# A change to a kernel

A Trainium2 kernel in Tile for eight cores. Each change is traced through the code before it is run; then its result is given, and at the end why.

## The inputs

From the reference program:

~~~python
kernel_name = 'mk_adaln_d1_jaxref_r8_3ce4e8'
_drawn_inputs = setup_float32
def setup_float32(seed: int=0):
    np.random.seed(seed)
    _w = jnp.asarray
    def _L0_attn_setup():
        import jax, jax.numpy as jnp
        import numpy as np
        B, S, D = (4, 256, 128)
        H = 16
        HD = D // H
        key = jax.random.key(0)
        ks = jax.random.split(key, 5)
        x = jax.random.normal(ks[0], (B, S, D), dtype=jnp.float32)
        w_qkv = jax.random.normal(ks[1], (3 * D, D), dtype=jnp.float32) * (1.0 / np.sqrt(D))
        b_qkv = jax.random.normal(ks[2], (3 * D,), dtype=jnp.float32) * 0.01
        w_out = jax.random.normal(ks[3], (D, D), dtype=jnp.float32) * (1.0 / np.sqrt(D))
        b_out = jax.random.normal(ks[4], (D,), dtype=jnp.float32) * 0.01
        return {'x': x, 'w_qkv': w_qkv, 'b_qkv': b_qkv, 'w_out': w_out, 'b_out': b_out}
    _L0_attn_in = _L0_attn_setup()
    def _L0_ffn_setup():
        import jax, jax.numpy as jnp
        import numpy as np
        import math
        DMODEL = 128
        DFF = 512
        NUM_EXPERTS = 8
        TOPK = 2
        CAP_FACTOR = 1.25
        EPS = 1.1920929e-07
        def _trunc_normal(key, shape, fan_in, scale=1.0):
            std = scale * (1.0 / fan_in) ** 0.5
            return jax.random.truncated_normal(key, -2.0, 2.0, shape, jnp.float32) * std
        key = jax.random.key(0)
        ks = jax.random.split(key, 5)
        return {'x': jax.random.normal(ks[0], (2, 256, DMODEL), jnp.float32), 'router_weight': _trunc_normal(ks[1], (NUM_EXPERTS, DMODEL), DMODEL), 'ff_pre_act_weight': _trunc_normal(ks[2], (NUM_EXPERTS, DFF, DMODEL), DMODEL), 'gate_weight': _trunc_normal(ks[3], (NUM_EXPERTS, DFF, DMODEL), DMODEL), 'ff_post_act_weight': _trunc_normal(ks[4], (NUM_EXPERTS, DMODEL, DFF), DFF)}
    _L0_ffn_in = _L0_ffn_setup()
    _L0_c = _w((lambda *s: np.random.randn(*s).astype(np.float32) * 0.05)(4, 128))
    _L0_wmod = _w((lambda *s: np.random.randn(*s).astype(np.float32) * 0.05)(128, 6 * 128) * 128 ** (-0.5))
    _d = {'L0_attn_x': _L0_attn_in['x'], 'L0_attn_w_qkv': _L0_attn_in['w_qkv'], 'L0_attn_b_qkv': _L0_attn_in['b_qkv'], 'L0_attn_w_out': _L0_attn_in['w_out'], 'L0_attn_b_out': _L0_attn_in['b_out'], 'L0_ffn_router_weight': _L0_ffn_in['router_weight'], 'L0_ffn_ff_pre_act_weight': _L0_ffn_in['ff_pre_act_weight'], 'L0_ffn_gate_weight': _L0_ffn_in['gate_weight'], 'L0_ffn_ff_post_act_weight': _L0_ffn_in['ff_post_act_weight'], 'L0_c': _L0_c, 'L0_wmod': _L0_wmod}
    _x0 = _d['L0_attn_x']
    _d['L0_attn_x'] = jax.random.normal(jax.random.fold_in(jax.random.key(0), 1), (4, 1024, 128), dtype=_x0.dtype)
    del _x0
    return _d
def setup_float32(seed=0):
    import zlib
    import numpy as np
    out = dict(_drawn_inputs(seed))
    spreads = {}
    factors = {'L0_attn_b_qkv': 8.0, 'L0_attn_b_out': 8.0}
    for name, (base, spread) in spreads.items():
        noise = np.random.default_rng([zlib.crc32(name.encode()), seed]).standard_normal(out[name].shape)
        drawn = base * np.exp(spread * noise) if base else spread * noise
        out[name] = jnp.asarray(drawn.astype(out[name].dtype))
    for name, factor in factors.items():
        out[name] = (out[name] * factor).astype(out[name].dtype)
    return out
def setup_inputs():
    return {k: jnp.asarray(v).astype(jnp.bfloat16) for k, v in setup_float32(0).items()}
~~~

## The kernel

This version passes the check below. Parts that the changes do not touch are left out, as marked.

~~~python
import contextlib
import numpy as np
import ml_dtypes
import concourse.bass as bass
import concourse.tile as tile
from concourse import mybir
from concourse.kernels.custom_comms.mesh import tile_mesh_allgather_device
F32 = mybir.dt.float32
BF = mybir.dt.bfloat16
ALU = mybir.AluOpType
ACTF = mybir.ActivationFunctionType
AX = mybir.AxisListType
GROUPS = [list(range(8))]
ALLC = ("core_a", "core_b", "hbm")
NEG = -1.0e30
CAP = 64
def input_shard_spec():
    return {
        "L0_attn_x": (("core_a", "core_b"), None, None),
        "L0_c": (("core_a", "core_b"), None),
        "L0_ffn_ff_pre_act_weight": (ALLC, None, None),
        "L0_ffn_gate_weight": (ALLC, None, None),
        "L0_ffn_ff_post_act_weight": (ALLC, None, None),
    }
def _consts():
    ident = np.eye(128, dtype=np.float32)
    tri = np.triu(np.ones((128, 128), np.float32), 1)
    iota = np.tile(np.arange(1, CAP + 1, dtype=np.float32)[None, :], (128, 1))
# ... lines 29 to 46 left out
def _slow_consts():
# ... lines 48 to 53 left out
    lower = np.tile(np.tril(np.ones((8, 8), np.float32), -1).reshape(1, 64), (128, 1))
# ... lines 55 to 63 left out
def kernel(tc, ins, outs):
# ... lines 65 to 84 left out
    wd_d = nc.dram_tensor("wscratch", [128, 8, 32], F32)
    with (
        contextlib.ExitStack() as stack,
        tc.tile_pool(name="const", bufs=1) as cp,
        tc.tile_pool(name="work", bufs=2) as wp,
        tc.tile_pool(name="small", bufs=3) as sp,
        tc.tile_pool(name="pp", bufs=4) as ppool,
        tc.tile_pool(name="psS", bufs=2, space=bass.MemoryType.PSUM) as psS,
        tc.tile_pool(name="psG", bufs=1, space=bass.MemoryType.PSUM) as psG,
        tc.tile_pool(name="psY", bufs=1, space=bass.MemoryType.PSUM) as psY,
        tc.tile_pool(name="psM", bufs=1, space=bass.MemoryType.PSUM) as psM,
    ):
        dum = cp.tile([128, 1], F32, name="dum")
        half = cp.tile([128, 1], F32, name="half")
        xt = cp.tile([128, 8, 128], BF, name="xt")
        xn = x_d[0].rearrange("(j t) d -> t j d", t=128)
        cc_ = cp.tile([128, 1], BF, name="ccol")
        wmod = cp.tile([128, 768], BF, name="wmod")
        cs0 = cp.tile([128, 144], BF, name="cs0")
        cs1 = cp.tile([128, 320], BF, name="cs1")
        ident, hm16 = cs0[:, 0:128], cs0[:, 128:144]
        tri, iota1, ones = cs1[:, 0:128], cs1[:, 128:192], cs1[:, 192:320]
        wq_n = cp.tile([128, 3, 128], BF, name="wq_n")
        bq = cp.tile([128, 4], BF, name="bq")
        cper = cp.tile([128, 256], BF, name="cper")
        perm, mk128 = cper[:, 0:128], cper[:, 128:256]
        we_n = cp.tile([128, 3, 512], BF, name="we_n")
        xv2 = x_d[0].rearrange("(m q t) d -> t q m d", t=2, q=128)
        xo = cp.tile([128, 4, 128], BF, name="xo")
        wo_n = cp.tile([128, 128], BF, name="wo_n")
        rw_n = cp.tile([8, 128], BF, name="rw_n")
        V = cp.tile([128, 8, 16, 9], BF, name="V")
        mine = [cp.tile([128, 128], BF, name=f"mine{i}") for i in range(4)]
        every = [cp.tile([128, 8, 128], BF, name=f"every{i}") for i in range(4)]
        wmine = cp.tile([128, 1536], BF, name="wmine")
        wall = cp.tile([128, 8, 1536], BF, name="wall")
        mhalf = half[:]
        ok = cp.tile([128, 4, 40], BF, name="ok")
        stat = cp.tile([128, 16], BF, name="stat")
        statall = cp.tile([128, 8, 16], BF, name="statall")
        flag = cp.tile([128, 1], mybir.dt.int32, name="flag")
        cc = stack.enter_context(tc.collective(replica_groups=GROUPS, shared_outs=[wall[:], statall[:]] + [t[:] for t in every], sems=6))
        wsem, gsem, *osem = cc.sems
        ET = mybir.EngineType
# ... lines 129 to 134 left out
        wz = cp.tile([128, 512], BF, name="wz")
        nc.vector.memset(wz[:], 0.0)
        def warm(k, n=512):
            wt = psS.tile([128, 2, 512], F32, name="warm", tag="S")
            for _ in range(k):
                nc.tensor.matmul(wt[:, 0, 0:n], lhsT=wz[:, 0:128], rhs=wz[:, 0:n], start=True, stop=True, skip_group_check=True)
# ... lines 141 to 165 left out
        st = cp.tile([128, 8, 6], F32, name="st1")
        mv = cp.tile([128, 8, 2], F32, name="mv1")
        rstd = cp.tile([128, 8], F32, name="rstd1")
        ve = cp.tile([128, 8], F32, name="ve1")
        xh = cp.tile([128, 8, 128], BF, name="xh")
        hT = cp.tile([128, 8, 128], BF, name="hT")
        QT = cp.tile([128, 512], BF, name="QT")
        KT = cp.tile([128, 1024], BF, name="KT")
        Qb = cp.tile([128, 4, 16, 128], BF, name="Qb")
        wT = cp.tile([128, 3, 128], BF, name="wT")
        mod = cp.tile([128, 8], F32, name="mod")
        oc = cp.tile([128, 2], F32, name="oc")
        qb = cp.tile([128, 2], F32, name="qb")
        gg = cp.tile([128, 2], F32, name="gg")
        hm = cp.tile([128, 16, 128], BF, name="hm_x")
        def gg_chain():
            sgn = sp.tile([128, 2], F32, name="sgn")
            gv = mod[:, 2:6:3]
            nc.vector.tensor_scalar(sgn[:], gv, 0.0, 2.0, ALU.is_ge, ALU.mult)
            nc.vector.tensor_scalar(sgn[:], sgn[:], -1.0, None, ALU.add)
            nc.vector.tensor_tensor(gg[:], gv, sgn[:], ALU.mult)
            nc.vector.scalar_tensor_tensor(gg[:], gg[:], 0.25, sgn[:], ALU.max, ALU.mult)
        def ln_stats(a, b):
            for j in range(a, b):
                nc.vector.bn_stats(st[:, j], xt[:, j])
            for j in range(a, b):
                nc.vector.bn_aggr(mv[:, j], st[:, j])
            nc.vector.tensor_scalar(ve[:, a:b], mv[:, a:b, 1], 1e-5, None, ALU.add)
            nc.gpsimd.tensor_tensor(rstd[:, a:b], ve[:, a:b], mhalf.to_broadcast([128, b - a]), ALU.pow)
        def ln_xh(a, b):
            for j in range(a, b):
                nc.vector.tensor_scalar(xh[:, j], xt[:, j], mv[:, j, 0:1], rstd[:, j : j + 1], ALU.subtract, ALU.mult)
        def perm_mm(tp, a, b):
            for j in range(a, b):
                nc.tensor.matmul(tp[:, (j - a) * 128 : (j - a + 1) * 128], lhsT=xh[:, j], rhs=perm, start=True, stop=True, skip_group_check=True)
        def q_mm(ps, i):
            nc.tensor.matmul(ps[:, 0:128], lhsT=wT[:, 0], rhs=hT[:, 2 * i : 2 * i + 2, 0:64], start=True, stop=True, skip_group_check=True)
        def qb_mul(eng, i, a, b):
            eng.tensor_tensor(Qb[:, i, a:b], QT[:, i * 128 : (i + 1) * 128].unsqueeze(1).to_broadcast([128, b - a, 128]), hm[:, a:b], ALU.mult)
        def v_evac(eng, ps, a, b):
            o, n = V[:, a:b, :, 0:8], ps.rearrange("p (j h e) -> p j h e", j=b - a, h=16)
            if eng is nc.scalar:
                eng.activation(o, n, ACTF.Copy)
            else:
                eng.tensor_copy(o, n)
        th = sp.tile([128, 1], F32, name="cth")
        nc.scalar.activation(th[:], cc_[:], ACTF.Tanh, scale=0.5)
        ln_stats(0, 2)
        th2 = sp.tile([128, 1], F32, name="cth2")
        nc.vector.tensor_scalar(th2[:], th[:], 0.5, 0.5, ALU.mult, ALU.add)
        sc = sp.tile([128, 1], BF, name="csil")
        nc.vector.tensor_tensor(sc[:], th2[:], cc_[:], ALU.mult)
        modp = psM.tile([128, 512], F32, name="m", tag="m")
        tpw = psG.tile([128, 1024], BF, name="tpw", tag="g")
# ... lines 220 to 233 left out
        Pd = [cp.tile([128, 2, 512], BF, name=f"Pd{n}") for n in range(4)]
        P0 = [cp.tile([128, 2, 512], BF, name=f"P0{n}") for n in range(3)]
# ... lines 236 to 240 left out
        ps0 = psS.tile([128, 1024], F32, name="ps0", tag="S")
        ps1 = psS.tile([128, 1024], F32, name="ps1", tag="S")
# ... lines 243 to 260 left out
        woT = cp.tile([128, 136], BF, name="woT")
        rwT = woT[:, 128:136]
        dgs = cp.tile([128, 128], BF, name="dgs")
        gbb = cp.tile([128, 128], F32, name="gbb")
        rwo = cp.tile([128, 16], BF, name="rwo")
        cst = cp.tile([128, 8], F32, name="cst")
        def prep(a, b, tiles, late):
# ... lines 268 to 272 left out
            ps = psG.tile([128, 512], F32, name="psx", tag="g")
# ... lines 274 to 280 left out
            psv = psG.tile([128, 512], F32, name="psv", tag="p")
# ... lines 282 to 305 left out
        def pool_qb(tiles):
            for i in tiles:
                for z in range(4):
                    qb_mul(nc.gpsimd, i, 4 * z, 4 * z + 4)
                    yield 2, False, False
        def misc_setup():
            wo_s = cp.tile([128, 128], BF, name="wo_s")
            nc.vector.tensor_scalar(wo_s[:], wo_n[:], gg[:, 0:1], None, ALU.mult)
            dg = cp.tile([128, 128], BF, name="dg")
            nc.vector.tensor_scalar(dg[:], ident, gg[:, 1:2], None, ALU.mult)
            bog = sp.tile([128, 2], F32, name="bog")
            nc.vector.tensor_tensor(bog[:, 0:1], bq[:, 3:4], gg[:, 0:1], ALU.mult)
            yield 1, True, False
            tp = psM.tile([128, 1024], BF, name="m", tag="m")
# ... lines 320 to 325 left out
            bcp = psM.tile([128, 512], F32, name="m", tag="m")
            nc.tensor.matmul(bcp[:, 136:144], lhsT=ones, rhs=rwo[:, 8:16], start=True, stop=True, skip_group_check=True)
            nc.tensor.matmul(bcp[:, 0:128], lhsT=ones, rhs=dg[:], start=True, stop=True, skip_group_check=True)
            nc.tensor.matmul(bcp[:, 128:129], lhsT=woT[:, 0:128], rhs=bq[:, 2:3], start=True, stop=True, skip_group_check=True)
            yield 1, False, True
            nc.vector.tensor_tensor(bog[:, 1:2], bog[:, 0:1], bcp[:, 128:129], ALU.add)
            nc.vector.tensor_scalar(dgs[:], ident, bog[:, 1:2], None, ALU.mult)
            nc.vector.tensor_copy(gbb[:], bcp[:, 0:128])
            nc.vector.tensor_copy(cst[:], bcp[:, 136:144])
            yield 1, False, False
        def weights():
            for m in range(3):
                yield 0, True, False
                tp = psM.tile([128, 1024], BF, name="m", tag="m")
                for c in range(4):
                    nc.tensor.transpose(tp[:, c * 128 : (c + 1) * 128], we_n[:, m, c * 128 : (c + 1) * 128], ident)
                yield 1, False, True
                nc.scalar.activation(wmine[:, m * 512 : (m + 1) * 512], tp[:, 0:512], ACTF.Copy)
            yield 1, False, False
            cc.remote_dma_broadcast_einops(wall[:], wmine[:], remote_sem=wsem, repeat="R p f -> S p R f")
            cc.wait_inc(wsem, 16, acquire=[wall[:]], expected_ns=9000)
            yield 1, False, False
        ov = out_d.rearrange("b (m q h) d -> m q b (h d)", h=2, q=128)
        cnt = {"d": 0, "z": 0}
        mk = mk128.unsqueeze(1).to_broadcast([128, 2, 128])
        def tile_units(i):
            out = []
            if i == 0:
                for hh in range(4):
# ... lines 355 to 357 left out
                    for bk in range(2):
                        for s in range(2):
                            h = hh * 4 + bk * 2 + s
                            pieces.append((bk, s * 256 + 64, h, 1, 64, 64))
                            pieces.append((bk, s * 256 + 128, h, 0, 0, 128))
                    vw = lambda t: t[:].rearrange("p b (s c) -> p b s c", s=2)[:, :, :, 64:256]
                    ms = []
                    for bk in range(2):
                        ms.append((nc.vector, lambda t, bk=bk: t[:, bk].rearrange("p (s c) -> p s c", s=2)[:, :, 64:192], mk))
                    out.append((i, pieces, pt, vw, ms))
                return out
            if i == 1:
                segs = [([3, 2, 1, 0], 64, True)]
            elif i == 2:
                segs = [([0, 1, 2], 0, False), ([5, 4, 3], 64, True)]
            else:
                segs = [([0, 1, 2, 3], 0, False), ([7, 6, 5, 4], 64, True)]
            for hp in range(8):
                for js, off, dg_ in segs:
                    pieces = []
                    for bk in range(2):
                        h = hp * 2 + bk
                        col = off
                        for j in js:
                            w = 64 if j == 2 * i + 1 else 128
                            pieces.append((bk, col, h, j, 128 - w, w))
                            col += w
                    if dg_:
                        pt = Pd[cnt["d"] % 4]
                        cnt["d"] += 1
                        ms = [(nc.vector, lambda t: t[:, :, 64:192], mk)]
                    else:
                        pt = None
                        ms = []
                    vw = lambda t, off=off, col=col: t[:, :, off:col]
                    out.append((i, pieces, pt, vw, ms))
            return out
        ybank = None
        ffn = [0]
        def ydum(k):
            nc.tensor.matmul(ybank[:, 144 : 144 + k], lhsT=wz[:, 0:128], rhs=wz[:, 0:k], start=False, stop=True, skip_group_check=True)
        def emit_qk(u):
            i, pieces = u[0], u[1]
            S = psS.tile([128, 2, 512], F32, name="Sc", tag="S")
            nw = (256, 192, 192, 64)[i]
            if ybank is None:
                nc.tensor.matmul(S[:, 0, 0:nw], lhsT=wz[:, 0:128], rhs=wz[:, 0:nw], start=True, stop=True, skip_group_check=True)
            else:
                ydum(64 if ffn[0] else 352)
            for (bk, col, h, j, qo, w) in pieces:
                nc.tensor.matmul(
                    S[:, bk, col : col + w],
                    lhsT=KT[:, j * 128 : (j + 1) * 128],
                    rhs=Qb[:, i, h, qo : qo + w],
                    start=True, stop=True, skip_group_check=True,
                )
            return S
        def emit_exp(u, S):
            pt = u[2]
            if pt is None:
                pt = ppool.tile([128, 2, 512], BF, name="Pf")
            nc.scalar.activation(u[3](pt), u[3](S), ACTF.Exp)
            return pt
        def emit_mask(u, pt):
            for (eng, sl, m_) in u[4]:
                eng.tensor_tensor(sl(pt), sl(pt), m_, ALU.mult)
        def emit_pv(u, pt, y, first):
            for (bk, col, h, j, qo, w) in u[1]:
                nc.tensor.matmul(
                    y[:, h, :], lhsT=pt[:, bk, col + w - 128 : col + w], rhs=V[:, j, h, :],
                    start=first, stop=True, skip_group_check=True,
                )
                first = False
        def post(i, y):
            def mt(dt=F32):
                if i == 3:
                    z = psS.tile([128, 1024 if dt == F32 else 2048], dt, name="mS", tag="S")
                    return z
                return psM.tile([128, 512 if dt == F32 else 1024], dt, name="m", tag="m")
            hold = i < 3
            wm = warm
            if i == 3:
                rD = sp.tile([128, 16], F32, name="rD")
                nc.vector.reciprocal(rD[:], y[:, :, 8])
                yn = wp.tile([128, 16, 8], BF, name="yn")
                nc.vector.tensor_tensor(yn[:], y[:, :, 0:8], rD[:].unsqueeze(2).to_broadcast([128, 16, 8]), ALU.mult)
                while any(ln["g"] is misc for ln in lanes):
                    yield 1, False, False
                yield 0, False, False
                tp = mt(BF)
                nc.tensor.transpose(tp[:, 0:128], yn[:].rearrange("p a b -> p (a b)"), ident)
                wm(1)
                yT = wp.tile([128, 128], BF, name="yT")
                nc.vector.tensor_copy(yT[:], tp[:, 0:128])
                yield 1, False, False
                po = mt()
                nc.tensor.matmul(po[:, 0:128], lhsT=ones, rhs=dgs[:], start=True, stop=False)
                nc.tensor.matmul(po[:, 0:128], lhsT=yT[:], rhs=woT[:, 0:128], start=False, stop=True)
                wm(2)
                x1 = wp.tile([128, 128], F32, name="x1")
                nc.vector.tensor_tensor(x1[:], xo[:, i], po[:, 0:128], ALU.add)
                st2 = sp.tile([128, 6], F32, name="st2")
                nc.vector.bn_stats(st2[:], x1[:])
                mv2 = sp.tile([128, 2], F32, name="mv2")
                nc.vector.bn_aggr(mv2[:], st2[:])
                xc = wp.tile([128, 128], BF, name="xc")
                nc.vector.tensor_scalar(xc[:], x1[:], mv2[:, 0:1], None, ALU.subtract)
                ve2 = sp.tile([128, 1], F32, name="ve2")
                nc.vector.tensor_scalar(ve2[:], mv2[:, 1:2], 1e-5, None, ALU.add)
                rs = sp.tile([128, 1], F32, name="rs2")
                nc.gpsimd.tensor_tensor(rs[:], ve2[:], mhalf, ALU.pow)
                tp = mt(BF)
                nc.tensor.transpose(tp[:, 0:128], xc[:], ident)
                wm(1)
                yield 1, False, False
                xcT = wp.tile([128, 128], BF, name="xcT")
                nc.vector.tensor_copy(xcT[:], tp[:, 0:128])
                pl = mt()
                nc.tensor.matmul(pl[:, 0:8], lhsT=xcT[:], rhs=rwo[:, 0:8], start=True, stop=True)
                wm(1)
                xh2 = wp.tile([128, 128], BF, name="xh2")
                lg = sp.tile([128, 8], F32, name="lg3")
                nc.vector.scalar_tensor_tensor(lg[:], pl[:, 0:8], rs[:], cst[:], ALU.mult, ALU.add)
                pl = lg
                m8 = sp.tile([128, 8], F32, name="m8")
                nc.vector.max(m8[:], pl[:, 0:8])
                M = sp.tile([128, 8], BF, name="M")
                nc.vector.tensor_scalar(M[:], pl[:, 0:8], m8[:, 1:2], None, ALU.is_ge)
                nh = sp.tile([128, 1], F32, name="nh")
                nc.vector.tensor_scalar(nh[:], m8[:, 1:2], -0.5, None, ALU.mult)
                E1 = sp.tile([128, 8], F32, name="E1")
                nc.vector.tensor_scalar(E1[:], pl[:, 0:8], m8[:, 0:1], None, ALU.is_equal)
                nc.gpsimd.tensor_scalar(xh2[:], x1[:], mv2[:, 0:1], rs[:], ALU.subtract, ALU.mult)
                yield 1, False, False
                pp = mt()
                nc.tensor.matmul(pp[:, 0:8], lhsT=tri, rhs=M[:], start=True, stop=True)
                wm(2)
                T = sp.tile([128, 1], F32, name="T")
                nc.scalar.activation(T[:], m8[:, 0:1], ACTF.Tanh, bias=nh[:], scale=0.5)
                pm = sp.tile([128, 8], BF, name="pm")
                nc.vector.scalar_tensor_tensor(pm[:], pp[:, 0:8], 1.0, M[:], ALU.add, ALU.mult)
                P = wp.tile([128, 8, CAP], BF, name="P")
                nc.vector.tensor_tensor(P[:], pm[:].unsqueeze(2).to_broadcast([128, 8, CAP]), iota1.unsqueeze(1).to_broadcast([128, 8, CAP]), ALU.is_equal)
                yield 1, False, False
                pg = mt()
                nc.tensor.matmul(pg[:, 0:512], lhsT=xh2[:], rhs=P[:].rearrange("p a b -> p (a b)"), start=True, stop=True)
                wm(3)
                w2 = sp.tile([128, 1], F32, name="w2")
                nc.vector.tensor_scalar(w2[:], T[:], -0.5, 0.5, ALU.mult, ALU.add)
                A = sp.tile([128, 8], F32, name="A")
                nc.vector.tensor_scalar(A[:], E1[:], T[:], w2[:], ALU.mult, ALU.add)
                W = sp.tile([128, 8], BF, name="W")
                nc.vector.tensor_tensor(W[:], A[:], M[:], ALU.mult)
                Pw = wp.tile([128, 8, CAP], BF, name="Pw")
                nc.gpsimd.tensor_tensor(Pw[:], P[:], W[:].unsqueeze(2).to_broadcast([128, 8, CAP]), ALU.mult)
                hG = wp.tile([128, 8, CAP], BF, name="hG")
                nc.scalar.activation(hG[:].rearrange("p a b -> p (a b)"), pg[:, 0:512], ACTF.Identity, bias=mod[:, 3:4], scale=oc[:, 1:2])
                PT = wp.tile([128, 4, 128], BF, name="PT")
                def pw_t():
                    tp = mt(BF)
                    for kk in range(4):
                        nc.tensor.transpose(tp[:, kk * 128 : (kk + 1) * 128], Pw[:, 2 * kk : 2 * kk + 2].rearrange("p a b -> p (a b)"), ident)
                    nc.vector.tensor_copy(PT[:].rearrange("p a b -> p (a b)"), tp[:, 0:512])
                yield 1, False, False
            else:
                rD = sp.tile([128, 16], F32, name="rD")
                nc.vector.reciprocal(rD[:], y[:, :, 8])
                yn = wp.tile([128, 16, 8], BF, name="yn")
                nc.vector.tensor_tensor(yn[:], y[:, :, 0:8], rD[:].unsqueeze(2).to_broadcast([128, 16, 8]), ALU.mult)
                while any(ln["g"] is misc for ln in lanes):
                    yield 1, False, False
                yield 0, hold, False
                tp = mt(BF)
                nc.tensor.transpose(tp[:, 0:128], yn[:].rearrange("p a b -> p (a b)"), ident)
                yield 1, False, hold
                yT = wp.tile([128, 128], BF, name="yT")
                nc.vector.tensor_copy(yT[:], tp[:, 0:128])
                po = mt()
                nc.tensor.matmul(po[:, 0:128], lhsT=ones, rhs=dgs[:], start=True, stop=False)
                nc.tensor.matmul(po[:, 0:128], lhsT=yT[:], rhs=woT[:, 0:128], start=False, stop=True)
                yield 1, False, hold
                x1 = wp.tile([128, 128], F32, name="x1")
                nc.vector.tensor_tensor(x1[:], xo[:, i], po[:, 0:128], ALU.add)
                st2 = sp.tile([128, 6], F32, name="st2")
                nc.vector.bn_stats(st2[:], x1[:])
                mv2 = sp.tile([128, 2], F32, name="mv2")
                nc.vector.bn_aggr(mv2[:], st2[:])
                ve2 = sp.tile([128, 1], F32, name="ve2")
                nc.vector.tensor_scalar(ve2[:], mv2[:, 1:2], 1e-5, None, ALU.add)
                rs = sp.tile([128, 1], F32, name="rs2")
                nc.gpsimd.tensor_tensor(rs[:], ve2[:], mhalf, ALU.pow)
                yield 1, hold, False
                xh2 = wp.tile([128, 128], BF, name="xh2")
                nc.vector.tensor_scalar(xh2[:], x1[:], mv2[:, 0:1], rs[:], ALU.subtract, ALU.mult)
                tp = mt(BF)
                nc.tensor.transpose(tp[:, 0:128], xh2[:], ident)
                yield 1, False, hold
                h2T = wp.tile([128, 128], BF, name="h2T")
                nc.vector.tensor_scalar(h2T[:], tp[:, 0:128], oc[:, 1:2], mod[:, 3:4], ALU.mult, ALU.add)
                pl = mt()
                nc.tensor.matmul(pl[:, 0:8], lhsT=h2T[:], rhs=rwT, start=True, stop=True)
                yield 1, False, hold
                m8 = sp.tile([128, 8], F32, name="m8")
                nc.vector.max(m8[:], pl[:, 0:8])
                M = sp.tile([128, 8], BF, name="M")
                nc.vector.tensor_scalar(M[:], pl[:, 0:8], m8[:, 1:2], None, ALU.is_ge)
                nh = sp.tile([128, 1], F32, name="nh")
                nc.vector.tensor_scalar(nh[:], m8[:, 1:2], -0.5, None, ALU.mult)
                E1 = sp.tile([128, 8], F32, name="E1")
                nc.vector.tensor_scalar(E1[:], pl[:, 0:8], m8[:, 0:1], None, ALU.is_equal)
                pp = mt()
                nc.tensor.matmul(pp[:, 0:8], lhsT=tri, rhs=M[:], start=True, stop=True)
                yield 1, False, hold
                T = sp.tile([128, 1], F32, name="T")
                nc.scalar.activation(T[:], m8[:, 0:1], ACTF.Tanh, bias=nh[:], scale=0.5)
                pm = sp.tile([128, 8], BF, name="pm")
                nc.vector.scalar_tensor_tensor(pm[:], pp[:, 0:8], 1.0, M[:], ALU.add, ALU.mult)
                P = wp.tile([128, 8, CAP], BF, name="P")
                nc.vector.tensor_tensor(P[:], pm[:].unsqueeze(2).to_broadcast([128, 8, CAP]), iota1.unsqueeze(1).to_broadcast([128, 8, CAP]), ALU.is_equal)
                pg = mt()
                nc.tensor.matmul(pg[:, 0:512], lhsT=xh2[:], rhs=P[:].rearrange("p a b -> p (a b)"), start=True, stop=True)
                w2 = sp.tile([128, 1], F32, name="w2")
                nc.vector.tensor_scalar(w2[:], T[:], -0.5, 0.5, ALU.mult, ALU.add)
                A = sp.tile([128, 8], F32, name="A")
                nc.vector.tensor_scalar(A[:], E1[:], T[:], w2[:], ALU.mult, ALU.add)
                W = sp.tile([128, 8], BF, name="W")
                nc.vector.tensor_tensor(W[:], A[:], M[:], ALU.mult)
                Pw = wp.tile([128, 8, CAP], BF, name="Pw")
                nc.gpsimd.tensor_tensor(Pw[:], P[:], W[:].unsqueeze(2).to_broadcast([128, 8, CAP]), ALU.mult)
                yield 1, False, hold
                hG = wp.tile([128, 8, CAP], BF, name="hG")
                nc.scalar.activation(hG[:].rearrange("p a b -> p (a b)"), pg[:, 0:512], ACTF.Identity, bias=mod[:, 3:4], scale=oc[:, 1:2])
                tp = mt(BF)
                for kk in range(4):
                    nc.tensor.transpose(tp[:, kk * 128 : (kk + 1) * 128], Pw[:, 2 * kk : 2 * kk + 2].rearrange("p a b -> p (a b)"), ident)
                yield 1, False, hold
                PT = wp.tile([128, 4, 128], BF, name="PT")
                nc.vector.tensor_copy(PT[:].rearrange("p a b -> p (a b)"), tp[:, 0:512])
            nc.gpsimd.tensor_scalar(ok[:, i, 0:16], rD[:], 1e-30, None, ALU.is_ge)
            nc.gpsimd.tensor_scalar(ok[:, i, 16:32], rD[:], 1e25, None, ALU.is_le)
            nc.gpsimd.tensor_scalar(ok[:, i, 32:40], pm[:], float(CAP), None, ALU.is_le)
            nc.gpsimd.tensor_tensor(stat[:, 0:8], stat[:, 0:8], M[:], ALU.add)
            acts = []
            gps = {}
            ts = {}
            def gp_mm(k):
                if i == 3 and k == 2:
                    g_ = psG.tile([128, 512], F32, name="gg_", tag="g")
                    p_ = psG.tile([128, 512], F32, name="gp_", tag="p")
                    gps[k] = (g_[:], p_[:])
                elif i == 3:
                    gt = psS.tile([128, 2, 512], F32, name="gt", tag="S")
                    gps[k] = (gt[:, 0], gt[:, 1])
                else:
                    g_ = psM.tile([128, 512], F32, name="m", tag="m") if k % 2 else psG.tile([128, 512], F32, name="gg_", tag="g")
                    p_ = psG.tile([128, 512], F32, name="gp_", tag="p")
                    gps[k] = (g_[:], p_[:])
                for m in (0, 1):
                    for e in range(2):
                        for c in range(4):
                            o = (c * 2 + e) * CAP
                            nc.tensor.matmul(
                                gps[k][m][:, o : o + CAP],
                                lhsT=wall[:, 2 * k + e, m * 512 + c * 128 : m * 512 + (c + 1) * 128],
                                rhs=hG[:, 2 * k + e], start=True, stop=True, skip_group_check=True,
                            )
            def silu(k):
                t = wp.tile([128, 512], BF, name="tanh")
                a = wp.tile([128, 4, 2, CAP], BF, name=f"a{k}")
                acts.append(a)
                if tail[0]:
                    if i == 2:
                        v = wp.tile([128, 512], BF, name="v")
                        nc.scalar.activation(v[:], gps[k][1], ACTF.Copy)
                        nc.scalar.activation(t[:], gps[k][0], ACTF.Silu)
                        nc.gpsimd.tensor_tensor(a[:].rearrange("p a b c -> p (a b c)"), v[:], t[:], ALU.mult)
                        return
                    nc.scalar.activation(t[:], gps[k][0], ACTF.Silu)
                    nc.vector.tensor_tensor(a[:].rearrange("p a b c -> p (a b c)"), gps[k][1], t[:], ALU.mult)
                    return
                v = wp.tile([128, 512], BF, name="v")
                nc.vector.tensor_scalar(v[:], gps[k][1], 0.5, None, ALU.mult)
                nc.scalar.activation(t[:], gps[k][0], ACTF.Tanh, scale=0.5)
                ts[k] = (t, v)
            def glu(k):
                if k not in ts:
                    return
                t, v = ts[k]
                u = wp.tile([128, 512], BF, name="u")
                nc.vector.scalar_tensor_tensor(u[:], t[:], 1.0, gps[k][0], ALU.add, ALU.mult)
                nc.gpsimd.tensor_tensor(acts[k][:].rearrange("p a b c -> p (a b c)"), v[:], u[:], ALU.mult)
            def pe_mm(k):
                for e in range(2):
                    for c in range(4):
                        nc.tensor.matmul(
                            pe[64 * e : 64 * e + 64, k], lhsT=acts[k][:, c, e],
                            rhs=wall[:, 2 * k + e, 1024 + c * 128 : 1024 + (c + 1) * 128],
                            start=(k == 0 and c == 0), stop=(c == 3), skip_group_check=True,
                        )
            gp_mm(0)
            if i == 3:
                gp_mm(1)
                pe_t = psM.tile([128, 512], F32, name="m", tag="m")
                pe = pe_t[:].rearrange("p (a b) -> p a b", a=4)
                eo = wp.tile([128, 4, 128], BF, name="eo")
                pf = psY.tile([128, 512], F32, name="y")[:]
                def fin(k):
                    nc.vector.tensor_tensor(eo[:, k], pe[:, k], gbb[:], ALU.mult)
                    nc.tensor.matmul(pf[:, 0:128], lhsT=PT[:, k], rhs=eo[:, k], start=(k == 0), stop=(k == 3))
                for k in range(4):
                    silu(k)
                    if k < 2:
                        gp_mm(k + 2)
                    if k == 1:
                        pw_t()
                    if k == 2:
                        with nc.allow_low_precision("counts of at most 160 are exact"):
                            nc.vector.reduce_sum(stat[:, 8:9], ok[:].rearrange("p a b -> p (a b)"), axis=AX.X)
                        cc.remote_dma_broadcast_einops(statall[:], stat[:], remote_sem=gsem, repeat="R p f -> S p R f")
                        cc.wait_inc(gsem, 16, acquire=[statall[:]], expected_ns=3000)
                    pe_mm(k)
                    if k == 2:
                        warm(1)
                    if k:
                        fin(k - 1)
                fin(3)
                nc.vector.tensor_tensor(mine[i][:], pf[:, 0:128], x1[:], ALU.add)
            else:
                ffn[0] += 1
                yield 1, False, hold
                for k in range(4):
                    if k:
                        glu(k - 1)
                    silu(k)
                    if k < 3:
                        gp_mm(k + 1)
                    yield 1, False, hold
                pe_t = psG.tile([128, 512], F32, name="pe", tag="p")
                pe = pe_t[:].rearrange("p (a b) -> p a b", a=4)
                glu(3)
                pe_mm(0)
                pe_mm(1)
                if not tail[0]:
                    yield 1, False, False
                pe_mm(2)
                pe_mm(3)
                ffn[0] -= 1
            if i < 3:
                yield 1, False, False
                eo = wp.tile([128, 4, 128], BF, name="eo")
                nc.scalar.activation(eo[:], pe, ACTF.Copy)
                yield 1, False, False
                pf = psG.tile([128, 512], F32, name="pf", tag="g")[:]
                for k in range(4):
                    nc.tensor.matmul(pf[:, 0:128], lhsT=PT[:, k], rhs=eo[:, k], start=(k == 0), stop=(k == 3))
                yield 1, False, False
                fg = wp.tile([128, 128], F32, name="fg")
                nc.vector.tensor_tensor(fg[:], pf[:, 0:128], gbb[:], ALU.mult)
                nc.vector.tensor_tensor(mine[i][:], x1[:], fg[:], ALU.add)
                yield 1, False, False
            cc.remote_dma_broadcast_einops(every[i][:], mine[i][:], remote_sem=osem[i], repeat="R p f -> S p R f")
            cc.wait_inc(osem[i], 16, acquire=[every[i][:]], expected_ns=3000)
            nc.sync.dma_start(out=ov[i], in_=every[i][:].rearrange("p (b h) d -> p b (h d)", h=2))
            yield 1, False, False
        lanes = []
        tail = [False]
        clock = [0]
        mlock = [None]
        def run_lanes(final=False):
            for ln in list(lanes):
                while ln in lanes and (final or ln["t"] <= clock[0]):
                    if ln["m"] and mlock[0] not in (None, ln["g"]):
                        break
                    try:
# ... lines 732 to 737 left out
                    except StopIteration:
                        lanes.remove(ln)
                        if mlock[0] is ln["g"]:
                            mlock[0] = None
        def add(g, delay=0, first=False):
            lanes.insert(0 if first else len(lanes), {"g": g, "t": clock[0] + delay, "m": False})
        def drain(g):
            while any(ln["g"] is g for ln in lanes):
                run_lanes()
                clock[0] += 1
# ... lines 748 to 753 left out
        N = len(units)
        S = emit_qk(units[0])
        y = None
        pts = {}
        def pv(n):
            nonlocal y, ybank
            i = units[n][0]
            first = n == 0 or units[n - 1][0] != i
            if first:
                ybank = psY.tile([128, 512], F32, name="y")
                y = ybank[:, 0:144].rearrange("p (a b) -> p a b", b=9)
            emit_pv(units[n], pts.pop(n), y, first)
            if n + 1 == N or units[n + 1][0] != i:
                add(post(i, y), first=i > 0)
        for n, u in enumerate(units):
            if n + 1 < N:
                ni = units[n + 1][0]
                if ni != u[0] and ni in preps:
                    drain(preps[ni])
                Sn = emit_qk(units[n + 1])
# ... lines 774 to 779 left out
            S = Sn
        tail[0] = True
        nc.scalar.activation(dum[:], dum[:], ACTF.Silu)
        pv(N - 1)
        while lanes:
            run_lanes()
            clock[0] += 1
        gt = psS.tile([128, 2, 512], F32, name="gsum", tag="S")
        nc.tensor.matmul(gt[:, 0, 0:128], lhsT=ones, rhs=statall[:].rearrange("p a b -> p (a b)"), start=True, stop=True)
        tot = sp.tile([128, 16], F32, name="tot")
        nc.vector.reduce_sum(tot[:], gt[:, 0, 0:128].rearrange("p (r s) -> p s r", s=16), axis=AX.X)
        tok = sp.tile([128, 12], F32, name="tok")
        nc.vector.reduce_sum(tok[:, 10:11], tot[:, 0:8], axis=AX.X)
        nc.vector.tensor_scalar(tok[:, 0:8], tot[:, 0:8], 1280.0, None, ALU.is_le)
        nc.vector.tensor_scalar(tok[:, 8:9], tok[:, 10:11], 8192.0, None, ALU.is_equal)
        nc.vector.tensor_scalar(tok[:, 9:10], tot[:, 8:9], 163840.0, None, ALU.is_equal)
        nc.vector.reduce_sum(tok[:, 11:12], tok[:, 0:10], axis=AX.X)
        nc.vector.tensor_scalar(flag[:], tok[:, 11:12], -1.0, 10.0, ALU.mult, ALU.add)
        sched.close()
        stack.close()
        def slow():
            with tc.tile_pool(name="slow", bufs=1) as lp, tc.tile_pool(name="slow2", bufs=2) as l2:
                par2 = nc.sync.partition_id()
                smask = lp.tile([128, 256], F32, name="smask")
                nc.sync.dma_start(out=smask[:], in_=smask_d[bass.ds(par2 % 2, 1)].squeeze(0))
                myidx = lp.tile([128, 4], F32, name="myidx")
                nc.sync.dma_start(out=myidx[:], in_=idx_d[bass.ds(par2, 1)].squeeze(0))
                lower = lp.tile([128, 64], F32, name="lower")
                nc.sync.dma_start(out=lower[:], in_=lower_d[:, :])
                order = lp.tile([128, 4096], F32, name="order")
                nc.sync.dma_start(out=order[:], in_=order_d[0:1, :].to_broadcast([128, 4096]))
                x1s = lp.tile([128, 4, 128], F32, name="x1s")
                h2s = lp.tile([128, 4, 128], BF, name="h2s")
                wts = lp.tile([128, 4, 8], F32, name="wts")
                wrk = lp.tile([128, 8, 4], F32, name="wrk")
                for i in range(4):
                    nb = 2 * i + 2
                    W = nb * 128
                    y = psY.tile([128, 512], F32, name="y")[:, 0:144].rearrange("p (a b) -> p a b", b=9)
                    for h in range(16):
                        S = psS.tile([128, 2, 512], F32, name="Sl", tag="S")
                        for j in range(nb):
                            nc.tensor.matmul(S[:, j // 4, (j % 4) * 128 : (j % 4 + 1) * 128], lhsT=Qb[:, i, h], rhs=KT[:, j * 128 : (j + 1) * 128], start=True, stop=True, skip_group_check=True)
                        Sf = S[:].rearrange("p a b -> p (a b)")
                        Sm = l2.tile([128, 1024], F32, name="Sm")
# ... lines 825 to 827 left out
                        mx = l2.tile([128, 1], F32, name="mx")
                        nc.vector.reduce_max(mx[:], Sm[:, 0:W], axis=AX.X)
                        nc.vector.tensor_scalar(Sm[:, 0:W], Sm[:, 0:W], mx[:], None, ALU.subtract)
                        Pb = l2.tile([128, 1024], BF, name="Pb")
                        nc.scalar.activation(Pb[:, 0:W], Sm[:, 0:W], ACTF.Exp)
                        tp = psM.tile([128, 1024], BF, name="m", tag="m")
                        for j in range(nb):
                            nc.tensor.transpose(tp[:, j * 128 : (j + 1) * 128], Pb[:, j * 128 : (j + 1) * 128], ident)
                        Pt = l2.tile([128, 1024], BF, name="Pt")
                        nc.vector.tensor_copy(Pt[:, 0:W], tp[:, 0:W])
                        for j in range(nb):
                            nc.tensor.matmul(y[:, h, :], lhsT=Pt[:, j * 128 : (j + 1) * 128], rhs=V[:, j, h, :], start=(h == 0 and j == 0), stop=True, skip_group_check=True)
                    rD = l2.tile([128, 16], F32, name="rDl")
                    nc.vector.reciprocal(rD[:], y[:, :, 8])
                    yn = l2.tile([128, 16, 8], BF, name="ynl")
                    nc.vector.tensor_tensor(yn[:], y[:, :, 0:8], rD[:].unsqueeze(2).to_broadcast([128, 16, 8]), ALU.mult)
                    tp = psM.tile([128, 1024], BF, name="m", tag="m")
                    nc.tensor.transpose(tp[:, 0:128], yn[:].rearrange("p a b -> p (a b)"), ident)
                    yT = l2.tile([128, 128], BF, name="yTl")
                    nc.vector.tensor_copy(yT[:], tp[:, 0:128])
                    po = psM.tile([128, 512], F32, name="m", tag="m")
# ... lines 849 to 851 left out
                    st2 = l2.tile([128, 6], F32, name="st2l")
                    nc.vector.bn_stats(st2[:], x1s[:, i])
                    mv2 = l2.tile([128, 2], F32, name="mv2l")
                    nc.vector.bn_aggr(mv2[:], st2[:])
                    ve2 = l2.tile([128, 1], F32, name="ve2l")
                    nc.vector.tensor_scalar(ve2[:], mv2[:, 1:2], 1e-5, None, ALU.add)
                    rs = l2.tile([128, 1], F32, name="rs2l")
                    nc.gpsimd.tensor_tensor(rs[:], ve2[:], mhalf, ALU.pow)
                    xh2 = l2.tile([128, 128], BF, name="xh2l")
                    nc.vector.tensor_scalar(xh2[:], x1s[:, i], mv2[:, 0:1], rs[:], ALU.subtract, ALU.mult)
                    tp = psM.tile([128, 1024], BF, name="m", tag="m")
                    nc.tensor.transpose(tp[:, 0:128], xh2[:], ident)
                    nc.vector.tensor_scalar(h2s[:, i], tp[:, 0:128], oc[:, 1:2], mod[:, 3:4], ALU.mult, ALU.add)
                    pl = psM.tile([128, 512], F32, name="m", tag="m")
                    nc.tensor.matmul(pl[:, 0:8], lhsT=h2s[:, i], rhs=rwT, start=True, stop=True)
                    lg = l2.tile([128, 8], F32, name="lg")
                    nc.vector.tensor_copy(lg[:], pl[:, 0:8])
                    G = l2.tile([128, 8, 8], F32, name="Gt")
                    Q = l2.tile([128, 8, 8], F32, name="Qt")
                    la = lg[:].unsqueeze(1).to_broadcast([128, 8, 8])
                    lb = lg[:].unsqueeze(2).to_broadcast([128, 8, 8])
                    nc.vector.tensor_tensor(G[:], la, lb, ALU.is_gt)
                    nc.vector.tensor_tensor(Q[:], la, lb, ALU.is_equal)
                    nc.vector.tensor_tensor(Q[:], Q[:], lower[:].rearrange("p (a b) -> p a b", a=8), ALU.mult)
                    nc.vector.tensor_tensor(G[:], G[:], Q[:], ALU.add)
                    sel = l2.tile([128, 8], F32, name="sel")
                    nc.vector.reduce_sum(sel[:], G[:], axis=AX.X)
                    nc.vector.tensor_scalar(sel[:], sel[:], 2.0, None, ALU.is_lt)
                    mx = l2.tile([128, 1], F32, name="mxr")
                    nc.vector.reduce_max(mx[:], lg[:], axis=AX.X)
                    nc.vector.tensor_scalar(lg[:], lg[:], mx[:], None, ALU.subtract)
                    ex = l2.tile([128, 8], F32, name="exl")
                    nc.scalar.activation(ex[:], lg[:], ACTF.Exp)
                    nc.vector.tensor_tensor(ex[:], ex[:], sel[:], ALU.mult)
                    sm = l2.tile([128, 1], F32, name="smr")
                    nc.vector.reduce_sum(sm[:], ex[:], axis=AX.X)
                    nc.vector.reciprocal(sm[:], sm[:])
                    nc.vector.tensor_scalar(wts[:, i], ex[:], sm[:], None, ALU.mult)
                    nc.vector.tensor_tensor(sel[:], sel[:], wts[:, i], ALU.add)
                    nc.vector.tensor_scalar(wrk[:, :, i], sel[:], -1.0, None, ALU.add)
                wev = lp.tile([128, 8, 32], F32, name="wev")
                tile_mesh_allgather_device(tc, wev[:], wrk[:].rearrange("p a b -> p (a b)"), "R p f -> S p R f", replica_groups=GROUPS)
                wv = lp.tile([128, 8, 8, 4], F32, name="wv")
                nc.vector.tensor_copy(wv[:], wev[:].rearrange("p r (e i) -> p e r i", e=8))
                nc.sync.dma_start(out=wd_d[:, :, :], in_=wv[:].rearrange("p e r i -> p e (r i)"))
                kw = lp.tile([128, 4, 8], F32, name="kw")
                for e in range(8):
                    wb = lp.tile([128, 128, 32], F32, name="wb")
                    nc.sync.dma_start(out=wb[:], in_=wd_d[:, e, :].unsqueeze(0).to_broadcast([128, 128, 32]))
                    wbf = wb[:].rearrange("p a b -> p (a b)")
                    for i in range(4):
                        gb_ = lp.tile([128, 4096], BF, name="cgb", tag="big")
# ... lines 904 to 909 left out
                ks = lp.tile([128, 4], F32, name="ks")
# ... lines 911 to 914 left out
                mine_s = lp.tile([128, 4, 128], BF, name="mine_s")
                for i in range(4):
                    acc = l2.tile([128, 128], F32, name="accl")
                    nc.vector.memset(acc[:], 0.0)
                    for e in range(8):
                        g_ = psG.tile([128, 512], F32, name="gg_", tag="g")
                        p_ = psG.tile([128, 512], F32, name="gp_", tag="p")
# ... lines 922 to 924 left out
                        t = l2.tile([128, 512], F32, name="tl")
# ... lines 926 to 928 left out
                        a = l2.tile([128, 512], BF, name="al")
                        nc.vector.tensor_tensor(a[:], t[:], p_[:], ALU.mult)
                        po = psM.tile([128, 512], F32, name="m", tag="m")
# ... lines 932 to 936 left out
                es = lp.tile([128, 4096], BF, name="cgb", tag="big")[:].rearrange("p (r f) -> p r f", r=8)
# ... lines 938 to 946 left out
~~~

## The check

Each version is built for the chip and then run in the instruction-level simulator with its race detector on. The run must end, and the outputs must be finite and agree with the reference within bounds. A version can fail by a data race, a semaphore race, a deadlock, NaN or inf, wrong values, a read of memory that it has not written, or a refusal by the build. The simulator fills memory that was never written with NaN and refuses most reads of bytes that still belong to an earlier tile. Tile gives a tile its slot at its first write; tiles of one tag take their slots in the order in which the code first writes them, while other ready work may be reordered; a deadlock over slots is found when the kernel is built. The race detector takes semaphore waits and drains, with what follows from them, as order. Queue order serves between TensorE's matmuls and transposes, except in the row-tile case below; on another engine it does not order a compute instruction's write after an earlier compute instruction's read, whatever the distance. It also counts as data races, when nothing orders them, two engines on one PSUM bank and 32-partition quadrant, reads included; two matmuls from different row tiles of one tiling mode into one bank and quadrant; and two Pool instructions in which different Q7 cores both read or both write the same 16 partitions, the cores being counted from each operand's start partition. A wait on an engine's compute instruction covers its earlier compute instructions. Most reads of SBUF or PSUM bytes last written under another tensor's name are refused, padding included.

## Change 1, to the kernel above

~~~diff
--- before.py
+++ after.py
@@ -514,7 +514,7 @@
                 nc.scalar.activation(hG[:].rearrange("p a b -> p (a b)"), pg[:, 0:512], ACTF.Identity, bias=mod[:, 3:4], scale=oc[:, 1:2])
                 PT = wp.tile([128, 4, 128], BF, name="PT")
                 def pw_t():
-                    tp = mt(BF)
+                    tp = psY.tile([128, 1024], BF, name="y")
                     for kk in range(4):
                         nc.tensor.transpose(tp[:, kk * 128 : (kk + 1) * 128], Pw[:, 2 * kk : 2 * kk + 2].rearrange("p a b -> p (a b)"), ident)
                     nc.vector.tensor_copy(PT[:].rearrange("p a b -> p (a b)"), tp[:, 0:512])
@@ -630,7 +630,7 @@
                         v = wp.tile([128, 512], BF, name="v")
                         nc.scalar.activation(v[:], gps[k][1], ACTF.Copy)
                         nc.scalar.activation(t[:], gps[k][0], ACTF.Silu)
-                        nc.gpsimd.tensor_tensor(a[:].rearrange("p a b c -> p (a b c)"), v[:], t[:], ALU.mult)
+                        nc.vector.tensor_tensor(a[:].rearrange("p a b c -> p (a b c)"), v[:], t[:], ALU.mult)
                         return
                     nc.scalar.activation(t[:], gps[k][0], ACTF.Silu)
                     nc.vector.tensor_tensor(a[:].rearrange("p a b c -> p (a b c)"), gps[k][1], t[:], ALU.mult)
@@ -652,35 +652,42 @@
                         nc.tensor.matmul(
                             pe[64 * e : 64 * e + 64, k], lhsT=acts[k][:, c, e],
                             rhs=wall[:, 2 * k + e, 1024 + c * 128 : 1024 + (c + 1) * 128],
-                            start=(k == 0 and c == 0), stop=(c == 3), skip_group_check=True,
+                            start=(k == (2 if i == 3 and k >= 2 else 0) and c == 0), stop=(c == 3), skip_group_check=True,
                         )
+            if i == 3:
+                pw_t()
             gp_mm(0)
             if i == 3:
                 gp_mm(1)
                 pe_t = psM.tile([128, 512], F32, name="m", tag="m")
-                pe = pe_t[:].rearrange("p (a b) -> p a b", a=4)
                 eo = wp.tile([128, 4, 128], BF, name="eo")
                 pf = psY.tile([128, 512], F32, name="y")[:]
-                def fin(k):
-                    nc.vector.tensor_tensor(eo[:, k], pe[:, k], gbb[:], ALU.mult)
-                    nc.tensor.matmul(pf[:, 0:128], lhsT=PT[:, k], rhs=eo[:, k], start=(k == 0), stop=(k == 3))
-                for k in range(4):
-                    silu(k)
-                    if k < 2:
-                        gp_mm(k + 2)
-                    if k == 1:
-                        pw_t()
-                    if k == 2:
-                        with nc.allow_low_precision("counts of at most 160 are exact"):
-                            nc.vector.reduce_sum(stat[:, 8:9], ok[:].rearrange("p a b -> p (a b)"), axis=AX.X)
-                        cc.remote_dma_broadcast_einops(statall[:], stat[:], remote_sem=gsem, repeat="R p f -> S p R f")
-                        cc.wait_inc(gsem, 16, acquire=[statall[:]], expected_ns=3000)
-                    pe_mm(k)
-                    if k == 2:
-                        warm(1)
-                    if k:
-                        fin(k - 1)
-                fin(3)
+                def fin(k, pb):
+                    nc.vector.tensor_tensor(eo[:, k : k + 2], pb, gbb[:].unsqueeze(1).to_broadcast([128, 2, 128]), ALU.mult)
+                    for kk in (k, k + 1):
+                        nc.tensor.matmul(pf[:, 0:128], lhsT=PT[:, kk], rhs=eo[:, kk], start=(kk == 0), stop=(kk == 3))
+                v4 = lambda t: t[:].rearrange("p (a b) -> p a b", a=4)
+                silu(0)
+                while len(lanes) > 1:
+                    yield 1, False, False
+                gp_mm(2)
+                pe = v4(pe_t)
+                pe_mm(0)
+                silu(1)
+                pe_mm(1)
+                pe_2 = psS.tile([128, 2, 512], F32, name="pe2", tag="S")
+                gp_mm(3)
+                with nc.allow_low_precision("counts of at most 160 are exact"):
+                    nc.vector.reduce_sum(stat[:, 8:9], ok[:].rearrange("p a b -> p (a b)"), axis=AX.X)
+                cc.remote_dma_broadcast_einops(statall[:], stat[:], remote_sem=gsem, repeat="R p f -> S p R f")
+                cc.wait_inc(gsem, 16, acquire=[statall[:]], expected_ns=3000)
+                silu(2)
+                fin(0, pe[:, 0:2])
+                pe = pe_2[:, 0].rearrange("p (a b) -> p a b", a=4)
+                pe_mm(2)
+                silu(3)
+                pe_mm(3)
+                fin(2, pe[:, 2:4])
                 nc.vector.tensor_tensor(mine[i][:], pf[:, 0:128], x1[:], ALU.add)
             else:
                 ffn[0] += 1
@@ -695,6 +702,8 @@
                 pe_t = psG.tile([128, 512], F32, name="pe", tag="p")
                 pe = pe_t[:].rearrange("p (a b) -> p a b", a=4)
                 glu(3)
+                if tail[0]:
+                    yield 1, False, False
                 pe_mm(0)
                 pe_mm(1)
                 if not tail[0]:
~~~

### Trace

**Step 1. The hunks in order.**
(a) `pw_t` takes `tp` from `psY` under name "y" ([128,1024] BF, 2 KiB, one bank) where it took a `psS` tile through `mt(BF)`.
(b) In `silu`, the tail branch of `i == 2` runs its product on `nc.vector`, not `nc.gpsimd`.
(c) `pe_mm` starts also at k = 2 when `i == 3`.
(d) `pw_t()` is called before `gp_mm(0)`.
(e) The `i == 3` tail is rewritten: `fin` works on pairs, a loop `while len(lanes) > 1` yields, `pe_2` is a new tile of tag "S", `pe` is rebound, and `warm(1)` goes.
(f) For `i < 3` a yield is added after `glu(3)` in the tail.

**Step 2. PSUM space.** Tag "S" has 2 slots of 2 banks, which makes 4. Tags "g" and "p" have one bank each, and "y" and "m" one each. The total is 8, which is all of PSUM. Does (a) open a new tag? `ybank`, `pf` and the slow path's `y` already share `name="y"` under different variable names, and with 8 banks in use they can only share one slot. The new `tp` carries the same name and also needs 2 KiB. `pe_2` names `tag="S"`. No bank is added.

**Step 3. The "y" slot.** First writes in order: `ybank` of tile 3, then `tp` (transposes in `pw_t`), then `pf` (matmul in `fin(0, ...)`). Accessors of `ybank` are `emit_pv`, `ydum`, `reciprocal(rD[:], y[:, :, 8])` and the `yn` product. Could a `ydum` follow the `tp` write? `ydum` is called only from `emit_qk`, and the last `emit_qk` is traced inside the unit loop, before `pv(N - 1)` adds `post(3, y)`. So `ybank` is free once `yn` is computed, which precedes `tp` by data (`yn` → `yT` → `x1` → ... → `Pw`). `tp` is freed by `nc.vector.tensor_copy(PT[:]...)`, emitted at once after the transposes. `pf` is written later. There is no cycle over this slot. Only columns 0:512 of `tp` are read, and 4 × 128 are written.

**Step 4. `pw_t` moved up.** It reads `Pw`, written by `nc.gpsimd.tensor_tensor(Pw[:], ...)` before the last yield, and writes all of `PT`. `PT` has 2 slots; the two earlier owners are posts 1 and 2. Post 3's PT needs the one of post 1 released, by post 1's `pf` matmuls. Those need nothing from post 3.

**Step 5. The loop `while len(lanes) > 1`.** The running lane stays in `lanes` until StopIteration, so 1 means post 3 alone. Could it spin for ever? The driver is `while lanes: run_lanes(); clock[0] += 1` with `final` false, and each trip yields 1, the form already used in `while any(ln["g"] is misc for ln in lanes)`. Post 3 passes `hold` nowhere and asks for no lock, so post 2 is not blocked by it. Some lines of `run_lanes` are left out; the printed ones show no wait of post 2 on post 3. The loop ends when post 2 ends.

What does post 3 hold while it spins? Both "S" slots hold gt0 and gt1; gt0 is freed by `silu(0)`. Post 2 writes only `psM` and `psG` (`mt` gives "m" for `i < 3`), so it needs no "S". `pe_t` of post 3 has had its `tile()` call but no write, and holds no "m". The same is true of its `eo`. `a0` has 2 slots, and post 3's copy occupies one until `pe_mm(0)`; should post 2's come later it takes the other after post 1's release. "tanh" tiles are read by the next product, so they drain.

**Step 6. "S" slots after the loop.** First-write order is gt0 (`gp_mm(0)`), gt1 (`gp_mm(1)`), gt3 (`gp_mm(3)`), pe_2 (`pe_mm(2)`); the `tile()` call of `pe_2` stands before `gp_mm(3)`, but the first write decides. gt3 needs gt0's readers, the two instructions of `silu(0)`, emitted before the loop. pe_2 needs gt1's readers in `silu(1)`, emitted before `gp_mm(3)`. Both come earlier in the code. `gsum` then takes the slot freed by `silu(3)` or `fin(2)`. No knot forms.

**Step 7. "g", "p", "m".** `gp_mm(2)` writes "g" and "p" after post 2 has emitted its `pe` evacuation and its `fg` read of `pf`. `pe_mm(0)` writes "m" after post 2's gps[3] readers. All releases precede.

**Step 8. Start flags.** For k=0, c=0 is true with e=0 (quadrants 0–1) and e=1 (2–3), so the whole `pe_t` bank's bits clear. k=1: `1 == 0` is false; columns 128:256 have clear bits, so c=0 overwrites and c=1..3 add. For k=2 with `i == 3`: `2 == 2` is true at c=0, so the `pe_2` bank clears for each e, and columns 256:384 are set. For k=3: `3 == 2` is false, and columns 384:512 are still clear, so c=0 overwrites. The Trainium skill states that `first_mm` clears the whole bank on the written quadrants, and that clear bits give an overwrite. For `i < 3` the expression reduces to the old one. Could k=2's start hurt k=0,1? They sit in another bank.

**Step 9. `pe` and `fin`.** `pe_mm` reads `pe` late: `v4(pe_t)` for k=0,1 and `pe_2[:, 0]` for k=2,3. `fin(0, pe[:, 0:2])` runs before the rebinding and takes columns 0:256, written by both halves e. `fin(2, pe[:, 2:4])` takes 256:512 of `pe_2`'s first bank. Shapes are [128,2,128] for PSUM input, `gbb` broadcast and `eo[:, k : k + 2]`. One PSUM tensor input is within VectorE's limit. `pf` starts at kk=0 and stops at kk=3; between the pairs only other banks are written. Any bits left in "y" would be cleared by that start. The sum of four terms is unchanged.

**Step 10. (b).** `v`, `t` and `a` are BF tiles in SBUF at partition 0, legal for VectorE. Values are the same product.

**Step 11. (f).** At the added yield the lock is given up. Is any PSUM tile pending? `silu(3)` and `glu(3)` have emitted the reads of gps[3]; `pe_t` of tag "p" is unwritten. Post 3 reaches "g"/"p"/"m" only after its loop. `tail[0]` cannot change between the two tests without a yield, so exactly one yield runs.

**Step 12. Status.** `reduce_sum` of `ok` now comes after all lanes, whose `ok` and `stat` writes are all emitted. `gsem` and `osem[i]` remain separate, each awaited for 16 once. Removing `warm(1)` takes only a dummy write away; it carried no wait that data needs.

**Step 13. Weighing.** The riskiest access is `pe_mm(2)` into `pe_2`, with a stale bank and a split accumulation; it is closed by the start at k=2 and the readers in `silu(1)`. Next is the spin loop, closed by post 2's independence. No fault was found; the version is expected to pass, with the remainder of doubt on the unseen lines of `run_lanes`.

Verdict before the run: it passes the check (chance of passing: 88 in 100).

### Result

The version passed the check.

## Why change 1 passed

A near version deadlocked:

~~~text
concourse.bass_interp.DeadlockException: Deadlock detected!
Tile gp__1984 (needed by I-1993, InstMatmult from kernel.py::619) is waiting for a slot of tag 'p' of pool 'psG' (bufs=1); all of that tag's slots are held by pe_1882.
If the tiles on a line above must be live at the same time, raise bufs= for their tag or give some of them another tag.
Core 0, ins I-1994, InstMatmult from kernel.py::619 deadlocked waiting for instruction I-1993, InstMatmult from kernel.py::619 to start in instruction I-1994
Core 0, ins I-1995, InstMatmult from kernel.py::619 deadlocked waiting for instruction I-1993, InstMatmult from kernel.py::619 to start in instruction I-1995
[cut]
~~~

From that version to this one:

~~~diff
--- before.py
+++ after.py
@@ -669,4 +669,6 @@
                 v4 = lambda t: t[:].rearrange("p (a b) -> p a b", a=4)
                 silu(0)
+                while len(lanes) > 1:
+                    yield 1, False, False
                 gp_mm(2)
                 pe = v4(pe_t)
~~~

The easiest place to break is `gp_mm(2)` of tile 3, which takes `gp_` from tag "p" of `psG` (bufs=1). Post 2 uses that slot for `pe_t` (name "pe") and frees it by `nc.scalar.activation(eo[:], pe, ACTF.Copy)`. The line that keeps it right is `while len(lanes) > 1`, ahead of `gp_mm(2)`: post 2 has left `lanes`, so that copy already stands earlier in the code.

The near version lacks those two lines. Its message says that gp__1984, needed by I-1993, waits for tag "p", held by pe_1882, and that I-1994 and I-1995 wait for I-1993 to start.

The rest of the cycle is cut. Likely: `pe_mm(0)` of post 3 queues on TensorE behind I-1993, so post 3's `eo` stays unwritten. Post 2's `eo`, of the same tag and later in the code, may not be written before it, so `pe` is never released.

Part of the deciding rule, one slot for a tag with `bufs=1` and first writes in code order, comes from the check and the message; the rest is `tc.manual_schedule`, under which an instruction that has to wait holds up everything written after it on its engine. The kernel before the change had the same `gp_mm(2)` and no loop; likely it was saved because post 2 lacked the added `if tail[0]` yield after `glu(3)` and reached its copy a step sooner (not run).

The trace in hindsight. Step 7 decided it: `gp_mm(2)` writes "g" and "p" "after post 2 has emitted its `pe` evacuation", which the near version shows to be the needed order. Step 13 puts `pe_mm(2)` first and treats the loop as a hang risk; it did not rank the "p" slot of step 7, which the near version shows to be the critical spot.

Steps 5 and 11 rest in part on left-out lines of `run_lanes`: that post 2 always advances, and that the lock is given up at the added yield. The pass settles that the loop ends, that no slot cycle forms and that the split start flags of step 8 give right values in the simulator. It settles nothing about the chip.

To carry over. When interleaved generators share a one-slot PSUM tag, check that the earlier owner's last reader is emitted before the next owner's first write. An added yield in one generator, or a removed drain in another, can reverse that order.
